# A change to a kernel

A Trainium2 kernel in raw Bass. Each change is traced through the code before it is run; then its result is given, and at the end why.

## The inputs

From the reference program:

~~~python
kernel_name = 'mk_seq_postln_d1_jaxref_r8_235fc1'
_drawn_inputs = setup_inputs
def setup_inputs(seed: int=0):
    np.random.seed(seed)
    _w = jnp.asarray
    def _L0_attn_setup():
        import jax, jax.numpy as jnp
        import numpy as np
        B, N, D, H = (4, 256, 128, 8)
        HD = D // H
        TEMPER = 1.0
        LN_EPS = 1e-05
        def _leaky(x):
            return jnp.where(x > 0, x, 0.01 * x)
        key = jax.random.key(seed)
        ks = jax.random.split(key, 6)
        return {'h': jax.random.normal(ks[0], (B, N, D), dtype=jnp.float32), 'Wl': jax.random.normal(ks[1], (D, D), dtype=jnp.float32) * D ** (-0.5), 'Wr': jax.random.normal(ks[2], (D, D), dtype=jnp.float32) * D ** (-0.5), 'att_l': jax.random.normal(ks[3], (1, HD), dtype=jnp.float32) * HD ** (-0.5), 'att_r': jax.random.normal(ks[4], (1, HD), dtype=jnp.float32) * HD ** (-0.5), 'Wf': jax.random.normal(ks[5], (D, D), dtype=jnp.float32) * D ** (-0.5), 'ln_gamma': jnp.ones((D,), dtype=jnp.float32), 'ln_beta': jnp.zeros((D,), dtype=jnp.float32)}
    _L0_attn_in = _L0_attn_setup()
    def _L0_ffn_setup():
        import jax, jax.numpy as jnp
        import numpy as np
        D_MODEL = 128
        D_HIDDEN = 512
        NUM_BANKS = 16
        NUM_SELECTED = 2
        key = jax.random.key(seed)
        ks = jax.random.split(key, 7)
        s = 0.02
        return {'tensor': jax.random.normal(ks[0], (4, 128, D_MODEL), dtype=jnp.float32), 'Wr': jax.random.normal(ks[1], (D_MODEL, NUM_BANKS), dtype=jnp.float32) * s, 'br': jnp.zeros((NUM_BANKS,), dtype=jnp.float32), 'W1': jax.random.normal(ks[2], (NUM_BANKS, D_MODEL, D_HIDDEN), dtype=jnp.float32) * s, 'b1': jnp.zeros((NUM_BANKS, D_HIDDEN), dtype=jnp.float32), 'W2': jax.random.normal(ks[3], (NUM_BANKS, D_HIDDEN, D_MODEL), dtype=jnp.float32) * s, 'b2': jnp.zeros((NUM_BANKS, D_MODEL), dtype=jnp.float32)}
    _L0_ffn_in = _L0_ffn_setup()
    _d = {'L0_attn_h': _L0_attn_in['h'], 'L0_attn_Wl': _L0_attn_in['Wl'], 'L0_attn_Wr': _L0_attn_in['Wr'], 'L0_attn_att_l': _L0_attn_in['att_l'], 'L0_attn_att_r': _L0_attn_in['att_r'], 'L0_attn_Wf': _L0_attn_in['Wf'], 'L0_attn_ln_gamma': _L0_attn_in['ln_gamma'], 'L0_attn_ln_beta': _L0_attn_in['ln_beta'], 'L0_ffn_Wr': _L0_ffn_in['Wr'], 'L0_ffn_br': _L0_ffn_in['br'], 'L0_ffn_W1': _L0_ffn_in['W1'], 'L0_ffn_b1': _L0_ffn_in['b1'], 'L0_ffn_W2': _L0_ffn_in['W2'], 'L0_ffn_b2': _L0_ffn_in['b2']}
    _x0 = _d['L0_attn_h']
    _d['L0_attn_h'] = jax.random.normal(jax.random.fold_in(jax.random.key(seed), 1), (8, 256, 128), dtype=_x0.dtype)
    del _x0
    return _d
def setup_inputs(seed=0):
    import zlib
    import numpy as np
    out = dict(_drawn_inputs(seed))
    spreads = {'L0_attn_ln_gamma': (1.0, 0.2),
     'L0_attn_ln_beta': (0.0, 0.1),
     'L0_ffn_br': (0.0, 0.619),
     'L0_ffn_b1': (0.0, 0.8),
     'L0_ffn_b2': (0.0, 0.625)}
    factors = {'L0_attn_Wl': 8.0,
     'L0_attn_att_l': 8.0,
     'L0_ffn_Wr': 3.81,
     'L0_ffn_W1': 7.143,
     'L0_ffn_W2': 5.526}
    for name, (base, spread) in spreads.items():
        noise = np.random.default_rng([zlib.crc32(name.encode()), seed]).standard_normal(out[name].shape)
        drawn = base * np.exp(spread * noise) if base else spread * noise
        out[name] = jnp.asarray(drawn.astype(out[name].dtype))
    for name, factor in factors.items():
        out[name] = (out[name] * factor).astype(out[name].dtype)
    return out
~~~

## The kernel

This version passes the check below. Parts that the changes do not touch are left out, as marked.

~~~python
import numpy as np
import concourse.bass as bass
from concourse import mybir
from contextlib import ExitStack
P = 128
B, N, D = 8, 256, 128
H, HD = 8, 16
E, F = 16, 512
TOK = B * N
NT = TOK // P
NLD = 4
TC = NT // NLD
CHUNKS = ((0, 2), (2, 2), (4, 4), (8, 4), (12, 4))
NCH = len(CHUNKS)
EARLY = NCH - 2
CW = TC * P
NHALF = 2
HB = B // NHALF
HW = HB * N
LANES = 32
FC = F // P
K2 = 2
Q = (TOK * K2 + E * (P - 1)) // P
QE = 8
LN_EPS = 1e-5
SLOPE = 0.01
REGION = TOK + P
XROWS = E * REGION
W = D + 2
DEPTH = 4
YROWS = K2 * TOK
DIAG_FROM = 12
GROUPS = ((0, 4), (4, 4), (8, 4), (12, 2), (14, 2))
NG = len(GROUPS)
TABLE_COLS = ((0, QE), (QE, Q))
def columns(widths):
    at, out = 0, {}
    for name, w in widths:
        out[name] = (at, at + w)
        at += w
    return out, at
PCOLS0, PW0 = columns([("wr_t", D), ("wl_t", D), ("att_r", LANES), ("att_l", LANES), ("head_of", H), ("ident", P)])
PCOLS, PW = columns([("wf_t", D), ("gamma", D), ("beta", D), ("gate_w", E), ("gate_b", E)])
CCOLS, CWID = columns([("before", P), ("token", NT), ("iota_e", E), ("part", 1), ("unfilled", 1), ("eps", 1),
# ... lines 45 to 48 left out
    def put(name, a):
        lo, hi = CCOLS[name]
        c[:, lo:hi] = a
# ... lines 52 to 71 left out
def routed_block(nc, h, h_t, first_params, params, consts, w1, w2, b1, b2, out, x_rows, y_rows):
    f32, bf16 = mybir.dt.float32, mybir.dt.bfloat16
    i32, u32 = mybir.dt.int32, mybir.dt.uint32
    ALU, ACT, AX = mybir.AluOpType, mybir.ActivationFunctionType, mybir.AxisListType.X
    ctx = ExitStack()
    with ctx:
        def sb(name, shape, dt=f32):
            return ctx.enter_context(nc.sbuf_tensor(name, shape, dt))
        def sem(name):
            return ctx.enter_context(nc.semaphore(name))
# ... lines 82 to 125 left out
        topi = sb("topi", [P, NT, 8], u32)
        pick = sb("pick", [P, 2, TC, K2, E])
        both = sb("both", [P, NT, E], bf16)
        exin = sb("exin", [P, NT, E + 1])
        exo = sb("exo", [P, NT, E + 1])
        esum = sb("esum", [P, NT])
        g12 = sb("g12", [P, NT * K2])
        rsel = sb("rsel", [P, TC, K2, E])
        slot = sb("slot", [P, NT * K2], i32)
        pad_rows = sb("pad_rows", [P, W])
        cnt = sb("cnt", [E, 2])
# ... lines 137 to 170 left out
        bk = [ctx.enter_context(nc.psum_tensor(f"bank{i}", [P, 512], f32)) for i in range(8)]
# ... lines 172 to 204 left out
        slot_ready, pads_ready, pads_out = sem("slot_ready"), sem("pads_ready"), sem("pads_out")
        dispatched = [sem(f"dispatched{r}") for r in range(2)]
        ntl_ready, off_ready, hot_ready, hot_row_ready, rows_summed, by_q_summed, tiles_ready, by_q_ready, offs_read = (
            sem("ntl_ready"), sem("off_ready"), sem("hot_ready"), sem("hot_row_ready"), sem("rows_summed"),
# ... lines 209 to 225 left out
        def tiles(j):
            return slice(TC * j, TC * (j + 1))
        def span(c):
            t0, n = CHUNKS[c]
            return t0, n, slice(t0, t0 + n)
        def by_tile(a, n):
            return a[:, 0:n * D].rearrange("p (t d) -> p t d", t=n)
        def loop(engine, step, cuts=()):
            full = Q // DEPTH
            for q in range(QE):
                step(q, q % DEPTH, q // DEPTH, 0)
            bounds = (QE // DEPTH,) + tuple(cuts) + (full,)
            for n, (lo, hi) in enumerate(zip(bounds, bounds[1:])):
                if lo < hi:
                    with engine.Fori(lo, hi) as i:
                        for k in range(DEPTH):
                            step(DEPTH * i + k, k, i, n)
            for q in range(DEPTH * full, Q):
                step(q, q % DEPTH, full, len(bounds) - 1)
        def known(q):
            return isinstance(q, int)
        @block.sync
        def _(sp):
            def load_ht(j):
                sp.dma_start(ht_sb[:, j * CW:(j + 1) * CW], h_t[:, j * CW:(j + 1) * CW]).then_inc(ht_in[j], 16)
            def load_h(j):
                sp.dma_start(h_sb[:, tiles(j), :], h[:, tiles(j), :]).then_inc(h_in[j], 16)
# ... lines 253 to 271 left out
            def fetch(q, k, i, part):
                if known(q) and q == 0:
                    sp.wait_ge(tiles_ready, 1)
                    sp.wait_ge(dispatched[0], 16 * K2 * CHUNKS[NCH - 1][0])
                at = sp.value_load(tile_row[0:1, bass.ds(q, 1)], min_val=0, max_val=E * REGION - P)
                if not known(q) or q >= DEPTH:
                    sp.wait_ge(xt_done, q - DEPTH + 1)
                    sp.wait_ge(dst_ready, q - DEPTH + 1)
                sp.dma_start(xg[:, k, :], x_rows[bass.ds(at, P), :]).then_inc(x_in[k], 16)
            for q in range(QE):
                fetch(q, q % DEPTH, q // DEPTH, 0)
            sp.wait_ge(tiles_ready, 2)
            sp.wait_ge(dispatched[1], 16 * K2 * CHUNKS[NCH - 1][1])
            with sp.Fori(QE // DEPTH, Q // DEPTH) as i:
                for k in range(DEPTH):
# ... lines 287 to 294 left out
            for g, (t0, n) in enumerate(GROUPS):
                if g < NG - 1:
                    sp.wait_ge(res_act, g + 1)
                else:
                    sp.wait_ge(res_dve, 1)
                sp.dma_start(out[:, t0:t0 + n, :], res[:, t0:t0 + n, :]).then_inc(out_done, 16)
            sp.wait_ge(out_done, 16 * NG)
        @block.scalar
        def _(act):
# ... lines 304 to 306 left out
            def low(j):
                s, c = j // 2, j % 2
                act.wait_ge(fr_ready, j + 1)
                nc.scalar.activation(leaky_r[:, s, c * CW:(c + 1) * CW], ps_r[c][:, :], ACT.Copy,
                                     scale=SLOPE).then_inc(low_r_ready, 1)
            def rel(j):
                s, c = j // 2, j % 2
                act.wait_ge(fl_ready, j + 1)
                nc.scalar.activation(neg_l[:, s, c * CW:(c + 1) * CW], ps_l[j][:, :], ACT.Relu, scale=-SLOPE)
                nc.scalar.activation(leaky_l[:, s, c * CW:(c + 1) * CW], ps_l[j][:, :],
                                     ACT.Relu).then_inc(pos_l_ready, 1)
            def col_exp(s):
                act.wait_ge(negmax_ready, s + 1)
                nc.scalar.activation(col[:, s, :], ps_sr[:, 0:N], ACT.Exp, bias=negmax[:, s:s + 1],
                                     accum_out=tot[:, s:s + 1]).then_inc(col_ready, 1)
            def row_exp(s):
                act.wait_ge(drop_ready, s + 1)
                nc.scalar.activation(row[:, s, :], drop[:, s, :], ACT.Exp, scale=-1.0)
                nc.scalar.activation(rrow[:, s, :], drop[:, s, :], ACT.Exp).then_inc(row_ready, 1)
            def spread_low(s):
                if s == 0:
                    act.wait_ge(cleared, 1)
                act.wait_ge(g_ready, s + 1)
                for b in range(HB // 2):
                    rows = slice(LANES * b, LANES * (b + 1))
                    ins = nc.scalar.activation(mixer[rows, s, b * D:(b + 1) * D], ps_sr[rows, 0:D], ACT.Copy)
                ins.then_inc(mixer_low, 1)
            def deviation(n, c):
                t0, k, T = span(c)
                act.wait_ge(mv_ready[n], c + 1)
                nc.scalar.activation(dev[:, n, T], mv[:, n, T, 1], ACT.Ln, bias=views["eps"]).then_inc(ln_ready, 1)
                lns[0] += 1
                act.wait_ge(ln_ready, lns[0])
                nc.scalar.activation(rstd[:, n, T], dev[:, n, T], ACT.Exp, scale=-0.5).then_inc(rstd_ready[n], 1)
            lns = [0]
            def dev1(c):
                if c == 0:
                    act.wait_ge(con_in, 16)
                deviation(0, c)
            def norm1(c):
                t0, k, T = span(c)
                act.wait_ge(shift_ready[0], c + 1)
                for t in range(t0, t0 + k):
                    ins = nc.scalar.activation(z_sb[:, t, :], ps_chunk[c][:, (t - t0) * D:(t - t0 + 1) * D], ACT.Identity,
                                               scale=rstd[:, 0, t:t + 1], bias=shift[:, 0, t:t + 1])
                ins.then_inc(z1_ready, 1)
            def dev2(c):
                deviation(1, c)
            def norm2(c):
                t0, k, T = span(c)
                act.wait_ge(shift_ready[1], c + 1)
                for t in range(t0, t0 + k):
                    ins = nc.scalar.activation(x1[:, t, :], v_sb[:, t, :], ACT.Identity, scale=rstd[:, 1, t:t + 1],
                                               bias=shift[:, 1, t:t + 1])
                ins.then_inc(x1_ready, 1)
            def turned(c):
                t0, k, T = span(c)
                act.wait_ge(x1t_ready, c + 1)
                if c >= 2:
                    act.wait_ge(lg_ready, c - 1)
                nc.scalar.activation(x1t[:, c % 2, 0:k * P], ps_chunk[c][:, 0:k * P], ACT.Copy).then_inc(x1t_copied, 1)
            low(0); low(1); rel(0); rel(1); col_exp(0); low(2); low(3); row_exp(0); rel(2); spread_low(0); dev1(0)
            col_exp(1); norm1(0); dev1(1); rel(3); norm1(1); dev2(0); turned(0); dev1(2); norm1(2); turned(1)
            dev2(1); row_exp(1); norm2(0); turned(2); norm2(1); dev2(2); spread_low(1); norm2(2); dev1(3); norm1(3)
            dev1(4); turned(3); dev2(3); norm1(4); norm2(3); turned(4); dev2(4); norm2(4)
            act.wait_ge(exin_ready, 1)
            nc.scalar.activation(exo[:, :, :], exin[:, :, :], ACT.Exp).then_inc(exo_ready, 1)
            held = [act.alloc_register(f"act_bank{k}") for k in range(2)]
            def load_w1(q, k):
                act.reg_load(held[k % 2], bank[0:1, bass.ds(q, 1)])
                e = act.snap(held[k % 2], min_val=0, max_val=E - 1)
                nc.scalar.activation(w1_now[:, k % 2, :], w1_sb[:, bass.ds(e * F, F)], ACT.Copy).then_inc(w1_ready, 1)
            def relu_high(q, k):
                act.wait_ge(up_high, q + 1)
                for c in range(FC // 2, FC):
                    ins = nc.scalar.activation(hid[:, k % 2, c, :], ps_h[1][:, (c % 2) * P:(c % 2 + 1) * P], ACT.Relu,
                                               bias=by_q[:, c, bass.ds(q, 1)])
                ins.then_inc(relu_act, 1)
            act.wait_ge(w_in, 16 * (E // 2 + 1))
            act.wait_ge(tiles_ready, 1)
            load_w1(0, 0)
            def step(q, k, i, part):
                if known(q) and q == 0:
                    act.wait_ge(by_q_ready, 1)
                if known(q) and q == QE - 1:
                    act.wait_ge(by_q_ready, 2)
                    act.wait_ge(gates_ready, 1)
                if not known(q) or q + 1 < Q:
                    load_w1(q + 1, k + 1)
                relu_high(q, k)
                if part == 1:
                    nc.scalar.activation(diag[:, bass.ds(q - DIAG_FROM, 1), :].rearrange("p o d -> p (o d)"),
                                         views["ident"], ACT.Copy, scale=g12[:, bass.ds(q - DIAG_FROM, 1)])
            loop(act, step, (DIAG_FROM // DEPTH, (DIAG_FROM + NT * K2) // DEPTH))
            nc.scalar.activation(std[:, NT:NT + 1], views["eps"], ACT.Sqrt).then_inc(diag_ready, 1)
            def last_dev(g):
                t0, n = GROUPS[g]
                act.wait_ge(last_mv_ready, g + 1)
                nc.scalar.activation(std[:, t0:t0 + n], last_mv[:, t0:t0 + n, 1], ACT.Sqrt,
                                     bias=views["eps"]).then_inc(std_ready, 1)
            def last_norm(g):
                t0, n = GROUPS[g]
                act.wait_ge(last_shift_ready, g + 1)
                for t in range(n):
                    ins = nc.scalar.activation(res[:, t0 + t, :], ps_acc[g][:, t * P:(t + 1) * P], ACT.Identity,
                                               scale=last_rstd[:, t0 + t:t0 + t + 1],
                                               bias=last_shift[:, t0 + t:t0 + t + 1])
                ins.then_inc(res_act, 1)
            last_dev(0)
            for g in range(1, NG):
                last_dev(g)
                last_norm(g - 1)
        @block.gpsimd
        def _(pool):
            nc.gpsimd.memset(ones_bf[:, :], 1.0).then_inc(ones_ready, 1)
            nc.gpsimd.memset(heads[:, :, :, :], 0.0)
            nc.gpsimd.memset(mixer[:, :, :], 0.0).then_inc(cleared, 1)
            nc.gpsimd.memset(pad_rows[:, :], 0.0)
            nc.gpsimd.memset(ones[:, :], 1.0).then_inc(cleared, 1)
            nc.gpsimd.memset(past[:, :], 0.0).then_inc(cleared, 1)
            pool.wait_ge(con_in, 16)
            pool.wait_ge(cleared, 2)
            nc.gpsimd.tensor_copy(pad_rows[:, D:D + 1], views["part"]).then_inc(pads_ready, 1)
            nc.gpsimd.tensor_copy(before_bf[:, :], views["before"]).then_inc(before_ready, 1)
            nc.gpsimd.tensor_copy(x1_rows[:, :, D:D + 1], views["token"].unsqueeze(2)).then_inc(tags_ready, 1)
            def subtract(j):
                s, cols = j // 2, slice(j % 2 * CW, (j % 2 + 1) * CW)
                pool.wait_ge(pos_l_ready, j + 1)
                nc.gpsimd.tensor_tensor(leaky_l[:, s, cols], leaky_l[:, s, cols], neg_l[:, s, cols],
                                        ALU.subtract).then_inc(leaky_l_ready, 1)
            def add_beta(j):
                if j == 0:
                    pool.wait_ge(par_in, 16)
                pool.wait_ge(h_in[j], 16)
                nc.gpsimd.tensor_tensor(h_beta[:, tiles(j), :], h_sb[:, tiles(j), :],
                                        views["beta"].unsqueeze(1).to_broadcast([P, TC, D]),
                                        ALU.add).then_inc(hbeta_ready, 1)
            def dispatch(c):
                t0, n, T = span(c)
                pool.wait_ge(slot_ready, c + 1)
                pool.wait_ge(x1_ready, c + 1)
                if c == 0:
                    pool.wait_ge(tags_ready, 1)
                    pool.wait_ge(pads_out, 16)
                for t in range(t0, t0 + n):
                    for k in range(K2 * t, K2 * (t + 1)):
                        nc.gpsimd.indirect_dma_start(x_rows[:, :],
                                                     bass.IndirectOffsetOnAxis(ap=slot[:, k:k + 1], axis=0),
                                                     x1_rows[:, t, :], None).then_inc(dispatched[c // (NCH - 1)], 16)
            subtract(0); subtract(1); add_beta(0); add_beta(1); add_beta(2); add_beta(3); subtract(2); subtract(3)
            dispatch(0); dispatch(1); dispatch(2); dispatch(3); dispatch(4)
            for q in range(Q):
                pool.wait_ge(yo_ready, q + 1)
                nc.gpsimd.indirect_dma_start(y_rows[:, :], bass.IndirectOffsetOnAxis(ap=dst[:, q:q + 1], axis=0),
                                             yo[:, q % DEPTH, :], None, bounds_check=YROWS - 1,
                                             oob_is_err=False).then_inc(scattered[q % DEPTH], 16)
        @block.vector
        def _(dve):
            links = [0]
            def link(ins):
                links[0] += 1
                ins.then_inc(dve_link, 1)
                dve.wait_ge(dve_link, links[0])
            def leaky(j):
                s, cols = j // 2, slice(j % 2 * CW, (j % 2 + 1) * CW)
                dve.wait_ge(low_r_ready, j + 1)
                nc.vector.tensor_tensor(leaky_r[:, s, cols], ps_r[j % 2][:, :], leaky_r[:, s, cols],
                                        ALU.max).then_inc(leaky_r_ready, 1)
            def scores_r(s):
                dve.wait_ge(sr_ready, s + 1)
                nc.vector.tensor_reduce(negmax[:, s:s + 1], ps_sr[:, 0:N], AX, ALU.max,
                                        negate=True).then_inc(negmax_ready, 1)
            def scores_l(s):
                dve.wait_ge(sl_ready, s + 1)
                if s == 0:
                    dve.wait_ge(negmax_ready, 1)
                link(nc.vector.tensor_scalar(peak[:, s, :], ps_sl[:, 0:N], negmax[:, s:s + 1], None, ALU.subtract))
                nc.vector.scalar_tensor_tensor(drop[:, s, :], peak[:, s, :], negmax[:, s:s + 1], ps_sl[:, 0:N], ALU.add,
                                               ALU.subtract).then_inc(drop_ready, 1)
            def turn_col(s):
                dve.wait_ge(colt_ready, s + 1)
                nc.vector.tensor_copy(col_tok[:, s, :, :, :],
                                      ps_small[:, 0:2 * P].rearrange("p (u b k) -> p u b k", u=2, b=HB)[:, :, :, 0:H]
                                      ).then_inc(col_tok_ready, 1)
            def pool_h(s):
                dve.wait_ge(z_ready, s + 1)
                nc.vector.tensor_copy(pooled[:, s, :], ps_small[:, 256:256 + HB * H]).then_inc(pooled_ready, 1)
            def apart(s):
                dve.wait_ge(c_ready, s + 1)
                if s == 0:
                    dve.wait_ge(cleared, 1)
                nc.vector.tensor_tensor(heads[:, s, :, 0:H],
                                        ps_small[:, 320:320 + HB * H].rearrange("p (b k) -> p b k", b=HB),
                                        views["head_of"].unsqueeze(1).to_broadcast([D, HB, H]),
                                        ALU.mult).then_inc(heads_ready, 1)
            def spread_high(s):
                dve.wait_ge(g_ready, s + 1)
                for b in range(HB // 2, HB):
                    rows = slice(LANES * b, LANES * (b + 1))
                    ins = nc.vector.tensor_copy(mixer[rows, s, b * D:(b + 1) * D], ps_small[rows, 384:384 + D])
                ins.then_inc(mixer_high, 1)
            def scale_(s):
                dve.wait_ge(row_ready, s + 1)
                dve.wait_ge(col_ready, s + 1)
                link(nc.vector.reciprocal(rtot[:, s:s + 1], tot[:, s:s + 1]))
                nc.vector.scalar_tensor_tensor(scale[:, s, :], row[:, s, :], rtot[:, s:s + 1], rrow[:, s, :], ALU.mult,
                                               ALU.mult).then_inc(scale_ready, 1)
            def moments(n, c, source):
                t0, k, T = span(c)
                for t in range(t0, t0 + k):
                    ins = nc.vector.bn_stats(bst[:, n, t, :], source(t))
                link(ins)
                for t in range(t0, t0 + k):
                    ins = nc.vector.bn_aggr(mv[:, n, t, :], bst[:, n, t, :])
                ins.then_inc(mv_ready[n], 1)
            def scaling(n, c):
                t0, k, T = span(c)
                dve.wait_ge(rstd_ready[n], c + 1)
                nc.vector.scalar_tensor_tensor(shift[:, n, T], mv[:, n, T, 0], -1.0, rstd[:, n, T], ALU.mult,
                                               ALU.mult).then_inc(shift_ready[n], 1)
            def moments1(c):
                t0, k, T = span(c)
                dve.wait_ge(fh_ready, c + 1)
                moments(0, c, lambda t: ps_chunk[c][:, (t - t0) * D:(t - t0 + 1) * D])
            def scaling1(c):
                scaling(0, c)
            def affine(c):
                t0, k, T = span(c)
                dve.wait_ge(z1_ready, c + 1)
                if c == 0:
                    dve.wait_ge(par_in, 16)
                link(nc.vector.tensor_tensor(z_sb[:, T, :], z_sb[:, T, :],
                                             views["gamma"].unsqueeze(1).to_broadcast([P, k, D]), ALU.mult))
                dve.wait_ge(hbeta_ready, t0 // TC + 1)
                nc.vector.tensor_tensor(v_sb[:, T, :], z_sb[:, T, :], h_beta[:, T, :], ALU.add).then_inc(v_ready, 1)
            def moments2(c):
                dve.wait_ge(v_ready, c + 1)
                moments(1, c, lambda t: v_sb[:, t, :])
            def scaling2(c):
                scaling(1, c)
            def centre_gate(_):
                dve.wait_ge(gate_sum, 1)
                nc.vector.scalar_tensor_tensor(gate_c[:, :], ps_gate, -1.0 / D, views["gate_w"], ALU.mult,
                                               ALU.add).then_inc(gate_c_ready, 1)
            def logits(c):
                t0, k, T = span(c)
                dve.wait_ge(lg_ready, c + 1)
                dve.wait_ge(rstd_ready[1], c + 1)
                for t in range(t0, t0 + k):
                    ins = nc.vector.scalar_tensor_tensor(lg[:, t, :], ps_lg[:, E * (t - t0):E * (t - t0 + 1)],
                                                         rstd[:, 1, t:t + 1], views["gate_b"], ALU.mult, ALU.add)
                ins.then_inc(lg_read, 1)
                dve.wait_ge(lg_read, c + 1)
                for t in range(t0, t0 + k):
                    ins = nc.vector.max(top[:, t, :], lg[:, t, :])
                link(ins)
                for t in range(t0, t0 + k):
                    ins = nc.vector.max_index(topi[:, t, :], top[:, t, :], lg[:, t, :])
                link(ins)
                if c == 0:
                    dve.wait_ge(con_in, 16)
                link(nc.vector.tensor_tensor(
                    pick[:, c % 2, 0:k, :, :], views["iota_e"].unsqueeze(1).unsqueeze(1).to_broadcast([P, k, K2, E]),
                    topi[:, T, 0:K2].unsqueeze(3).to_broadcast([P, k, K2, E]), ALU.is_equal))
                nc.vector.tensor_tensor(both[:, T, :], pick[:, c % 2, 0:k, 0, :], pick[:, c % 2, 0:k, 1, :],
                                        ALU.add).then_inc(both_ready, 1)
                nc.vector.tensor_copy(x1_rows[:, T, D + 1:D + 2], topi[:, T, 0:1])
            def rank(c):
                t0, k, T = span(c)
                dve.wait_ge(rank_ready, c + 1)
                r = c - EARLY
                ins = nc.vector.tensor_tensor(
                    rsel[:, 0:k, :, :], pick[:, c % 2, 0:k, :, :],
                    ps_rank[:, 0:k * E].rearrange("p (t e) -> p t e", t=k).unsqueeze(2)
                    .to_broadcast([P, k, K2, E]), ALU.mult)
                link(ins)
                if c < NCH - 1:
                    ins = nc.vector.tensor_copy(cnt_all[:, :], ps_rank[0:1, k * E:(k + 1) * E])
                    ins.then_inc(rank_read if r < 0 else cnt_copied, 1)
                nc.vector.tensor_reduce(slot[:, K2 * t0:K2 * (t0 + k)],
                                        rsel[:, 0:k, :, :].rearrange("p t k e -> p (t k) e"), AX,
                                        ALU.max).then_inc(slot_ready, 1)
                if r >= 0:
                    nc.vector.scalar_tensor_tensor(junk_e[:, r, :], ps_count[0:E, :], 1.0, views["ident"][0:E, 0:E],
                                                   ALU.mult, ALU.mult, accum_out=cnt[:, r:r + 1]).then_inc(rank_read, 1)
            def count(r):
                dve.wait_ge(rank_read, EARLY + 1 + r)
                link(nc.vector.scalar_tensor_tensor(junk_e[:, r, :], views[("full_floor", "tile_floor")[r]][0:E, :],
                                                    cnt[:, r:r + 1], ones[0:E, 0:E], ALU.is_lt, ALU.mult,
                                                    accum_out=ntl[:, r:r + 1]))
                if r == 0:
                    nc.vector.tensor_copy(rest[:, r:r + 1], ntl[:, r:r + 1]).then_inc(ntl_ready, 1)
                else:
                    nc.vector.tensor_tensor(rest[:, r:r + 1], ntl[:, r:r + 1], done[:, :],
                                            ALU.subtract).then_inc(ntl_ready, 1)
            def offsets(r):
                lo, hi = TABLE_COLS[r]
                dve.wait_ge(off_ready, r + 1)
                link(nc.vector.tensor_copy(offs[:, r, :], ps_table[r][0:E, 0:2]))
                iota = views["tile"][0:E, lo:hi]
                link(nc.vector.tensor_scalar(from_q[:, lo:hi], iota, offs[:, r, 0:1], None, ALU.is_ge))
                if r == 0:
                    nc.vector.scalar_tensor_tensor(hot[:, lo:hi], iota, offs[:, r, 1:2], from_q[:, lo:hi], ALU.is_lt,
                                                   ALU.mult, accum_out=done[:, :]).then_inc(hot_ready, 1)
                    link(nc.vector.scalar_tensor_tensor(base_row[:, r:r + 1], offs[:, r, 0:1], -float(P),
                                                        views["first_row"][0:E, :], ALU.mult, ALU.add))
                else:
                    nc.vector.scalar_tensor_tensor(hot[:, lo:hi], iota, offs[:, r, 1:2], from_q[:, lo:hi], ALU.is_lt,
                                                   ALU.mult).then_inc(hot_ready, 1)
                    link(nc.vector.tensor_tensor(lead[:, r:r + 1], offs[:, r, 0:1], done[:, :], ALU.subtract))
                    nc.vector.tensor_tensor(last_row[:, :], cnt[:, r:r + 1], views["end_row"][0:E, :], ALU.add)
                    link(nc.vector.scalar_tensor_tensor(base_row[:, r:r + 1], lead[:, r:r + 1], -float(P),
                                                        views["first_row"][0:E, :], ALU.mult, ALU.add))
            def rows(r):
                lo, hi = TABLE_COLS[r]
                rows_q = views["tile_rows"][0:E, lo:hi]
                dve.wait_ge(hot_ready, r + 1)
                if r == 0:
                    link(nc.vector.tensor_scalar(at_row[:, 0, lo:hi], rows_q, base_row[:, r:r + 1], None, ALU.add))
                    nc.vector.tensor_tensor(hot_row[:, 0, lo:hi], at_row[:, 0, lo:hi], hot[:, lo:hi],
                                            ALU.mult).then_inc(hot_row_ready, 1)
                else:
                    nc.vector.tensor_scalar(want[:, lo:hi], rows_q, base_row[:, r:r + 1], None, ALU.add)
                    link(nc.vector.tensor_scalar(at_row[:, 0, lo:hi], rows_q, base_row[:, r:r + 1], last_row[:, :],
                                                 ALU.add, ALU.min))
                    link(nc.vector.scalar_tensor_tensor(at_row[:, 1, lo:hi], at_row[:, 0, lo:hi], float(P),
                                                        want[:, lo:hi], ALU.add, ALU.subtract))
                    nc.vector.tensor_tensor(hot_row[:, :, lo:hi], at_row[:, :, lo:hi],
                                            hot[:, lo:hi].unsqueeze(1).to_broadcast([E, 2, hi - lo]),
                                            ALU.mult).then_inc(hot_row_ready, 1)
            def tables(r):
                lo, hi = TABLE_COLS[r]
                n = hi - lo
                dve.wait_ge(rows_summed, r + 1)
                nc.vector.tensor_copy(tile_row[:, lo:hi], ps_table[r][0:1, 64:64 + n])
                nc.vector.tensor_copy(bank[:, lo:hi], ps_table[r][0:1, 160:160 + n]).then_inc(tiles_ready, 1)
                if r:
                    nc.vector.tensor_scalar(past[:, lo:hi], ps_table[r][:, 64 + n:64 + 2 * n], views["unfilled"],
                                            float(K2 * TOK), ALU.is_lt, ALU.mult)
                nc.vector.tensor_copy(by_q[:, FC, lo:hi], ps_table[r][:, 160:160 + n])
                dve.wait_ge(by_q_summed, r + 1)
                nc.vector.tensor_copy(by_q[:, 0:FC, lo:hi],
                                      ps_byq[r][:, 0:FC * n].rearrange("p (c q) -> p c q", c=FC)
                                      ).then_inc(by_q_ready, 1)
            leaky(0); leaky(1); scores_r(0); leaky(2); turn_col(0); scores_l(0); leaky(3); pool_h(0); apart(0)
            scale_(0); centre_gate(0); spread_high(0); moments1(0); scores_r(1); scaling1(0); moments1(1); affine(0)
            scaling1(1); moments2(0); moments1(2); turn_col(1); scaling2(0); affine(1); scaling1(2); moments2(1)
            scores_l(1); logits(0); affine(2); pool_h(1); rank(0); scaling2(1); moments2(2); apart(1); logits(1)
            scale_(1); spread_high(1); scaling2(2); rank(1); moments1(3); logits(2); scaling1(3); moments1(4)
            rank(2); affine(3); scaling1(4); moments2(3); scaling2(3); logits(3); affine(4); rank(3); moments2(4)
            count(0); logits(4); offsets(0); scaling2(4); rows(0); rank(4); count(1); tables(0); offsets(1); rows(1)
            tables(1)
            nc.vector.tensor_tensor(exin[:, :, 0:E], lg[:, :, :], top[:, :, 0:1].to_broadcast([P, NT, E]), ALU.subtract)
            nc.vector.tensor_tensor(exin[:, :, E:E + 1], top[:, :, 1:2], top[:, :, 0:1],
                                    ALU.subtract).then_inc(exin_ready, 1)
            def gates():
                g = g12[:, :].rearrange("p (t k) -> p t k", k=K2)
                dve.wait_ge(exo_ready, 1)
                link(nc.vector.tensor_reduce(esum[:, :], exo[:, :, 0:E], AX, ALU.add))
                link(nc.vector.reciprocal(g[:, :, 0], esum[:, :]))
                nc.vector.tensor_tensor(g[:, :, 1], exo[:, :, E], g[:, :, 0], ALU.mult).then_inc(gates_ready, 1)
            held = [dve.alloc_register(f"dve_bank{k}") for k in range(2)]
            def copy_xt(q, k):
                dve.wait_ge(xt_done, q + 1)
                nc.vector.tensor_copy(xt[:, k % 2, :], ps_x[:, 0:P]).then_inc(xt_copied, 1)
            def relu_low(q, k, c):
                if c == 0:
                    dve.wait_ge(up_low, q + 1)
                nc.vector.tensor_scalar(hid[:, k % 2, c, :], ps_h[0][:, c * P:(c + 1) * P],
                                        by_q[:, c, bass.ds(q, 1)], 0.0, ALU.add, ALU.max).then_inc(relu_dve, 1)
            def add_b2(q, k, i):
                dve.reg_load(held[k % 2], bank[0:1, bass.ds(q, 1)])
                e = dve.snap(held[k % 2], min_val=0, max_val=E - 1)
                dve.wait_ge(down_done, q + 1)
                if not known(q) or q >= DEPTH:
                    dve.wait_ge(scattered[k], 16 * i)
                nc.vector.tensor_tensor(yo[:, k, :], ps_y[k % 2][:, 0:D], b2_sb[:, bass.ds(e * D, D)],
                                        ALU.add).then_inc(yo_ready, 1)
            def index_first(q, k, n=2):
                if not known(q) or q:
                    dve.wait_ge(dst_ready, q)
                nc.vector.tensor_tensor(first[:, 0:n], tags[:, k:k + n, 1], by_q[:, FC, bass.ds(q, n)],
                                        ALU.is_equal).then_inc(first_link, n)
            def index_row(q, k, n=2):
                dve.wait_ge(first_link, q + n)
                nc.vector.scalar_tensor_tensor(row_no[:, 0:n], first[:, 0:n], float(TOK), tags[:, k:k + n, 0],
                                               ALU.mult, ALU.add).then_inc(row_no_link, n)
            def index(q, k, n=2):
                dve.wait_ge(row_no_link, q + n)
                nc.vector.tensor_tensor(dst[:, bass.ds(q, n)], row_no[:, 0:n], past[:, bass.ds(q, n)],
                                        ALU.add).then_inc(dst_ready, n)
# ... lines 698 to 707 left out
            def step(q, k, i, part):
# ... lines 709 to 712 left out
                more = not known(q) or q + 1 < Q
                n = 2 if not known(q) or q + 2 < Q else 1
                if k % 2:
                    index_first(q + 1, (k + 1) % DEPTH, n)
# ... lines 717 to 726 left out
            def last_moments(g):
                t0, n = GROUPS[g]
                dve.wait_ge(acc_done, g + 1)
                for t in range(n):
                    ins = nc.vector.bn_stats(last_bst[:, t0 + t, :], ps_acc[g][:, t * P:(t + 1) * P])
                link(ins)
                for t in range(n):
                    ins = nc.vector.bn_aggr(last_mv[:, t0 + t, :], last_bst[:, t0 + t, :])
                ins.then_inc(last_mv_ready, 1)
            def last_scale(g):
                t0, n = GROUPS[g]
                dve.wait_ge(std_ready, g + 1)
                link(nc.vector.reciprocal(last_rstd[:, t0:t0 + n], std[:, t0:t0 + n]))
                nc.vector.scalar_tensor_tensor(last_shift[:, t0:t0 + n], last_mv[:, t0:t0 + n, 0], -1.0,
                                               last_rstd[:, t0:t0 + n], ALU.mult, ALU.mult).then_inc(last_shift_ready, 1)
# ... lines 742 to 753 left out
        def _(pe):
            ident = views["ident"]
            def right(j):
                if j == 0:
                    pe.wait_ge(wr_in, 16)
                pe.wait_ge(ht_in[j], 16)
                if j >= 2:
                    pe.wait_ge(leaky_r_ready, j - 1)
                nc.tensor.matmul(ps_r[j % 2][:, :], views["wr_t"], ht_sb[:, j * CW:(j + 1) * CW], start=True,
                                 stop=True).then_inc(fr_ready, 1)
            def left(j):
                if j == 0:
                    pe.wait_ge(par0_in, 16)
                pe.wait_ge(ht_in[j], 16)
                if j >= 2:
                    pe.wait_ge(leaky_r_ready, j + 1)
                nc.tensor.matmul(ps_l[j][:, :], views["wl_t"], ht_sb[:, j * CW:(j + 1) * CW], start=True,
                                 stop=True).then_inc(fl_ready, 1)
            def scores_r(s):
                if s:
                    pe.wait_ge(mixer_low, s)
                pe.wait_ge(leaky_r_ready, 2 * s + 2)
                for b in range(HB):
                    ins = nc.tensor.matmul(ps_sr[LANES * b:LANES * (b + 1), 0:N], views["att_r"],
                                           leaky_r[:, s, b * N:(b + 1) * N], start=True, stop=True,
                                           tile_position=(0, LANES * b))
                ins.then_inc(sr_ready, 1)
            def scores_l(s):
                if s:
                    pe.wait_ge(drop_ready, s)
                pe.wait_ge(leaky_l_ready, 2 * s + 2)
                for b in range(HB):
                    ins = nc.tensor.matmul(ps_sl[LANES * b:LANES * (b + 1), 0:N], views["att_l"],
                                           leaky_l[:, s, b * N:(b + 1) * N], start=True, stop=True,
                                           tile_position=(0, LANES * b))
                ins.then_inc(sl_ready, 1)
            def turn_col(s):
                if s:
                    pe.wait_ge(heads_ready, s)
                pe.wait_ge(col_ready, s + 1)
                for u in range(2):
                    ins = nc.tensor.transpose(ps_small[:, u * P:(u + 1) * P], col[:, s, u * P:(u + 1) * P], ident)
                ins.then_inc(colt_ready, 1)
            def pool_h(s):
                for u in range(2):
                    pe.wait_ge(h_in[2 * s + u], 16)
                pe.wait_ge(col_tok_ready, s + 1)
                for b in range(HB):
                    for u in range(2):
                        ins = nc.tensor.matmul(ps_small[:, 256 + H * b:256 + H * (b + 1)],
                                               h_sb[:, 2 * TC * s + TC * u + b, :], col_tok[:, s, u, b, :],
                                               start=u == 0, stop=u == 1)
                ins.then_inc(z_ready, 1)
            def apart(s):
                pe.wait_ge(pooled_ready, s + 1)
                nc.tensor.matmul(ps_small[:, 320:320 + HB * H], views["wr_t"], pooled[:, s, :], start=True,
                                 stop=True).then_inc(c_ready, 1)
            def cross(s):
                if s == 0:
                    pe.wait_ge(par_in, 16)
                else:
                    pe.wait_ge(mixer_high, s)
                pe.wait_ge(heads_ready, s + 1)
                stacked = heads[:, s, :, :].rearrange("d b k -> d (b k)")
                nc.tensor.matmul(ps_sr[:, 0:D], stacked, views["wf_t"], start=True, stop=True)
                nc.tensor.matmul(ps_small[:, 384:384 + D], stacked, views["wf_t"], start=True,
                                 stop=True).then_inc(g_ready, 1)
            def carry_h(c):
                t0, k, T = span(c)
                pe.wait_ge(par0_in, 16)
                pe.wait_ge(h_in[t0 // TC], 16)
                if c == 1:
                    pe.wait_ge(pos_l_ready, 2)
                if c in (2, 3):
                    pe.wait_ge(pos_l_ready, c + 1)
                if c == 4:
                    pe.wait_ge(drop_ready, 2)
                nc.tensor.matmul(ps_chunk[c][:, 0:k * D].rearrange("p (t d) -> p t d", t=k), ident, h_sb[:, T, :],
                                 start=True, stop=False)
            def mix(c):
                t0, k, T = span(c)
                s, u, b0 = t0 // (NT // NHALF), t0 // TC % 2, t0 % TC
                pe.wait_ge(mixer_low, s + 1)
                pe.wait_ge(mixer_high, s + 1)
                pe.wait_ge(scale_ready, s + 1)
                nc.tensor.matmul(ps_chunk[c][:, 0:k * D], scale[:, s, u * P:(u + 1) * P],
                                 mixer[:, s, b0 * D:(b0 + k) * D], start=False, stop=True).then_inc(fh_ready, 1)
            def sum_gate(_):
                pe.wait_ge(cleared, 2)
                pe.wait_ge(par_in, 16)
                pe.wait_ge(pos_l_ready, 1)
                nc.tensor.matmul(ps_gate, ones[:, :], views["gate_w"], start=True, stop=True).then_inc(gate_sum, 1)
            def turn(c):
                t0, k, T = span(c)
                pe.wait_ge(v_ready, c + 1)
                for t in range(k):
                    ins = nc.tensor.transpose(ps_chunk[c][:, t * P:(t + 1) * P], v_sb[:, t0 + t, :], ident)
                ins.then_inc(x1t_ready, 1)
            def logits(c):
                t0, k, T = span(c)
                if c:
                    pe.wait_ge(rank_read, c)
                else:
                    pe.wait_ge(gate_c_ready, 1)
                pe.wait_ge(x1t_copied, c + 1)
                for t in range(k):
                    ins = nc.tensor.matmul(ps_lg[:, E * t:E * (t + 1)], x1t[:, c % 2, t * P:(t + 1) * P],
                                           gate_c[:, :], start=True, stop=True)
                ins.then_inc(lg_ready, 1)
            def rank(c):
                t0, k, T = span(c)
                if c == 0:
                    pe.wait_ge(con_in, 16)
                    pe.wait_ge(before_ready, 1)
                    pe.wait_ge(cleared, 2)
                pe.wait_ge(lg_read, c + 1)
                if c == 0:
                    nc.tensor.matmul(ps_rank[:, 0:E * (k + 1)], ones[0:1, :],
                                     views["row0"][0:1, :].unsqueeze(1).to_broadcast([1, k + 1, E]), start=True,
                                     stop=False, skip_group_check=True)
                else:
                    pe.wait_ge(rank_read, c)
                    if c > EARLY:
                        pe.wait_ge(cnt_copied, 1)
                    nc.tensor.matmul(ps_rank[:, 0:E * (k + 1)], ones[0:1, :],
                                     cnt_all[:, :].unsqueeze(1).to_broadcast([1, k + 1, E]), start=True, stop=False,
                                     skip_group_check=True)
                pe.wait_ge(both_ready, c + 1)
                for t in range(k):
                    nc.tensor.matmul(ps_rank[:, E * (t + 1):E * (k + 1)], ones_bf[:, :],
                                     both[:, t0 + t, :].unsqueeze(1).to_broadcast([P, k - t, E]),
                                     start=False, stop=False, skip_group_check=True)
                nc.tensor.matmul(ps_rank[:, 0:E * k].rearrange("p (t e) -> p t e", t=k), before_bf[:, :], both[:, T, :],
                                 start=False, stop=True, skip_group_check=True).then_inc(rank_ready, 1)
            def offsets(r):
                pe.wait_ge(ntl_ready, r + 1)
                if r:
                    pe.wait_ge(tiles_ready, r)
                    pe.wait_ge(by_q_ready, r)
                nc.tensor.matmul(ps_table[r][0:E, 0:1], views["to_bank"][0:E, :], rest[:, r:r + 1], start=True, stop=True)
                nc.tensor.matmul(ps_table[r][0:E, 1:2], views["upto_bank"][0:E, :], rest[:, r:r + 1], start=True,
                                 stop=True).then_inc(off_ready, 1)
            def rows(r):
                lo, hi = TABLE_COLS[r]
                n = hi - lo
                pe.wait_ge(hot_row_ready, r + 1)
                for u in range(1 + r):
                    nc.tensor.matmul(ps_table[r][:, 64 + u * n:64 + (u + 1) * n], ones[0:E, :], hot_row[:, u, lo:hi],
                                     start=True, stop=True)
                nc.tensor.matmul(ps_table[r][:, 160:160 + n], views["bank_no"][0:E, :], hot[:, lo:hi], start=True,
                                 stop=True).then_inc(rows_summed, 1)
            def tables(r):
                lo, hi = TABLE_COLS[r]
                n = hi - lo
                pe.wait_ge(b_in, 16)
                pe.wait_ge(hot_ready, r + 1)
                for c in range(FC):
                    ins = nc.tensor.matmul(ps_byq[r][:, c * n:(c + 1) * n], b1_sb[:, c * P:(c + 1) * P], hot[:, lo:hi],
                                           start=True, stop=True)
                ins.then_inc(by_q_summed, 1)
            def small(bank, n):
                for _ in range(n):
                    nc.tensor.matmul(bank[0:LANES, 0:LANES], ones_bf[:, 0:LANES], ones_bf[:, 0:LANES], start=True,
                                     stop=True)
            def lead_in(n):
                pe.wait_ge(ones_ready, 1)
                small(ps_sl, n)
            right(0); right(1); left(0); left(1); scores_r(0); right(2); carry_h(0); right(3); turn_col(0)
            scores_l(0); left(2); pool_h(0); carry_h(1); apart(0); sum_gate(0); cross(0); carry_h(2); mix(0)
            scores_r(1); mix(1); left(3); mix(2); turn_col(1); turn(0); scores_l(1); logits(0); turn(1); pool_h(1)
            rank(0); turn(2); apart(1); logits(1); carry_h(3); cross(1); rank(1); mix(3); logits(2); carry_h(4)
            mix(4); rank(2); turn(3); logits(3); rank(3); turn(4); logits(4); offsets(0); rank(4); tables(0)
            rows(0); offsets(1); tables(1); rows(1)
            held = [pe.alloc_register(f"pe_bank{k}") for k in range(2)]
            def turn_x(q, k, i):
                pe.wait_ge(x_in[k % DEPTH], 16 * (i + 1))
                if not known(q) or q:
                    pe.wait_ge(xt_copied, q)
                nc.tensor.transpose(ps_x[:, 0:P], xg[:, k % DEPTH, 0:D], ident).then_inc(xt_done, 1)
            def up(q, k):
                pe.wait_ge(xt_copied, q + 1)
                pe.wait_ge(w1_ready, q + 1)
                for c in range(FC):
                    half = c // 2
                    if not known(q) or q:
                        if c == 0:
                            pe.wait_ge(relu_dve, 2 * q)
                        if c == FC // 2:
                            pe.wait_ge(relu_act, q)
                    ins = nc.tensor.matmul(ps_h[half][:, (c % 2) * P:(c % 2 + 1) * P],
                                           w1_now[:, k % 2, c * P:(c + 1) * P], xt[:, k % 2, :], start=True,
                                           stop=True)
                    if c % 2:
                        ins.then_inc((up_low, up_high)[half], 1)
            def down(q, k):
                e = pe.snap(held[k % 2], min_val=0, max_val=E - 1)
                pe.wait_ge(relu_dve, 2 * (q + 1))
                for c in range(FC):
                    if c == FC // 2:
                        pe.wait_ge(relu_act, q + 1)
                    ins = nc.tensor.matmul(ps_y[k % 2][:, 0:D], hid[:, k % 2, c, :],
                                           w2_sb[:, bass.ds(e * F + c * P, P)], start=c == 0, stop=c == FC - 1)
                ins.then_inc(down_done, 1)
            pe.wait_ge(w_in, 16 * (E // 2 + 1))
            pe.wait_ge(by_q_ready, 2)
            turn_x(0, 0, 0)
            turn_x(1, 1, 0)
            up(0, 0)
            def step(q, k, i, part):
                if not known(q) or q + 2 < Q:
                    turn_x(q + 2, k + 2, i + (k + 2) // DEPTH)
                if not known(q) or q + 1 < Q:
                    up(q + 1, k + 1)
                pe.reg_load(held[k % 2], bank[0:1, bass.ds(q, 1)])
                down(q, k)
            loop(pe, step)
            for g, (t0, n) in enumerate(GROUPS):
                if g == 3:
                    pe.wait_ge(relu_dve, 2 * Q)
                    pe.wait_ge(relu_act, Q)
                nc.tensor.matmul(ps_acc[g][:, 0:n * P].rearrange("p (t d) -> p t d", t=n), ident, x1[:, t0:t0 + n, :],
                                 start=True, stop=False)
            pe.wait_ge(diag_ready, 1)
            for g, (t0, n) in enumerate(GROUPS):
                pe.wait_ge(ya_in[t0 // TC], 16)
                for t in range(n):
                    nc.tensor.matmul(ps_acc[g][:, t * P:(t + 1) * P], diag[:, K2 * (t0 + t), :], ya[:, t0 + t, :],
                                     start=False, stop=False)
                pe.wait_ge(yb_in[t0 // TC], 16)
                for t in range(n):
                    ins = nc.tensor.matmul(ps_acc[g][:, t * P:(t + 1) * P], diag[:, K2 * (t0 + t) + 1, :],
                                           yb[:, t0 + t, :], start=False, stop=t == n - 1)
                ins.then_inc(acc_done, 1)
def kernel(L0_attn_h, L0_attn_Wl, L0_attn_Wr, L0_attn_att_l, L0_attn_att_r, L0_attn_Wf, L0_attn_ln_gamma,
           L0_attn_ln_beta, L0_ffn_Wr, L0_ffn_br, L0_ffn_W1, L0_ffn_b1, L0_ffn_W2, L0_ffn_b2):
    import concourse.bacc as bacc
    from concourse.bass_utils import run_bass_kernel_spmd
    a = [np.asarray(x) for x in (L0_attn_h, L0_attn_Wl, L0_attn_Wr, L0_attn_att_l, L0_attn_att_r, L0_attn_Wf,
                                 L0_attn_ln_gamma, L0_attn_ln_beta, L0_ffn_Wr, L0_ffn_br, L0_ffn_W1, L0_ffn_b1,
                                 L0_ffn_W2, L0_ffn_b2)]
    h, wl, wr, att_l, att_r, wf, gamma, beta, gw, gb, w1, b1, w2, b2 = a
    def rows(v):
        return np.broadcast_to(v.reshape(1, -1), (P, v.size))
    def head_lanes(v):
        lanes = np.zeros((D, LANES), np.float32)
        for lane in range(LANES):
            k = lane % H
            lanes[HD * k:HD * (k + 1), lane] = v.reshape(-1)
        return lanes
    head_of = (np.arange(D)[:, None] // HD == np.arange(H)[None]).astype(np.float32)
    ins = {
        "h": h.reshape(NHALF, HB, 2, P, D).transpose(3, 0, 2, 1, 4).reshape(P, NT, D),
        "h_t": h.reshape(TOK, D).T,
        "first_params": np.concatenate([wr.T, wl.T, head_lanes(att_r), head_lanes(att_l), head_of, np.eye(P, dtype=np.float32)],
                                       axis=1),
        "params": np.concatenate([wf.T, rows(gamma), rows(beta), gw, rows(gb)], axis=1),
        "consts": shape_constants(),
        "w1": w1.transpose(1, 0, 2).reshape(D, E * F),
        "w2": w2.reshape(E, FC, P, D).transpose(2, 0, 1, 3).reshape(P, E * F),
        "b1": b1.reshape(E, F),
        "b2": rows(b2),
    }
    ins = {k: np.ascontiguousarray(v) for k, v in ins.items()}
    nc = bacc.Bacc("TRN2", target_bir_lowering=False, num_devices=1)
    aps = [nc.dram_tensor(k, v.shape, mybir.dt.from_np(v.dtype), kind="ExternalInput").ap() for k, v in ins.items()]
    out = nc.dram_tensor("out", (P, NT, D), mybir.dt.float32, kind="ExternalOutput").ap()
    x_rows = nc.dram_tensor("x_rows", (XROWS, W), mybir.dt.float32, kind="Internal").ap()
    y_rows = nc.dram_tensor("y_rows", (YROWS, D), mybir.dt.float32, kind="Internal").ap()
# ... lines 1022 to 1026 left out
~~~

## The check

Each version is built for the chip and then run in the instruction-level simulator with its race detector on. The run must end, and the outputs must be finite and agree with the reference within bounds. A version can fail by a data race, a semaphore race, a deadlock, NaN or inf, wrong values, a read of memory that it has not written, or a refusal by the build. The simulator fills memory that was never written with NaN and refuses most reads of bytes that still belong to an earlier tile. The race detector takes semaphore waits and drains, with what follows from them, as order. Queue order serves between TensorE's matmuls and transposes, except in the row-tile case below; on another engine it does not order a compute instruction's write after an earlier compute instruction's read, whatever the distance. It also counts as data races, when nothing orders them, two engines on one PSUM bank and 32-partition quadrant, reads included; two matmuls from different row tiles of one tiling mode into one bank and quadrant; and two Pool instructions in which different Q7 cores both read or both write the same 16 partitions, the cores being counted from each operand's start partition. A wait on an engine's compute instruction covers its earlier compute instructions. Most reads of SBUF or PSUM bytes last written under another tensor's name are refused, padding included.

## Change 1, to the kernel above

~~~diff
--- before.py
+++ after.py
@@ -441,6 +441,7 @@
                 nc.gpsimd.tensor_tensor(h_beta[:, tiles(j), :], h_sb[:, tiles(j), :],
                                         views["beta"].unsqueeze(1).to_broadcast([P, TC, D]),
                                         ALU.add).then_inc(hbeta_ready, 1)
+            t_last = CHUNKS[NCH - 1][0]
             def dispatch(c):
                 t0, n, T = span(c)
                 pool.wait_ge(slot_ready, c + 1)
@@ -450,6 +451,9 @@
                     pool.wait_ge(pads_out, 16)
                 for t in range(t0, t0 + n):
                     for k in range(K2 * t, K2 * (t + 1)):
+                        before_last = k - 2 if c < NCH - 1 else k - 2 - K2 * t_last
+                        if before_last > 0:
+                            pool.wait_ge(dispatched[c // (NCH - 1)], 16 * (before_last + 1))
                         nc.gpsimd.indirect_dma_start(x_rows[:, :],
                                                      bass.IndirectOffsetOnAxis(ap=slot[:, k:k + 1], axis=0),
                                                      x1_rows[:, t, :], None).then_inc(dispatched[c // (NCH - 1)], 16)
~~~

### Trace

1. The diff has two hunks. Hunk one adds the Python constant `t_last = CHUNKS[NCH - 1][0]`, which is 12, in the Pool block. Hunk two adds, inside `dispatch`, the number `before_last` and, where it is positive, `pool.wait_ge(dispatched[c // (NCH - 1)], 16 * (before_last + 1))` before each indirect scatter into `x_rows`. The semaphores touched are `dispatched[0]` and `dispatched[1]`. No buffer, bank, shape or index of an operand changes.

2. Who increments and who waits. NCH = 5, so `c // (NCH - 1)` is 0 for c = 0..3 and 1 for c = 4. Chunks 0..3 cover tiles 0..11, so k = 0..23 and `dispatched[0]` ends at 24 * 16 = 384. Chunk 4 covers tiles 12..15, so k = 24..31 and `dispatched[1]` ends at 8 * 16 = 128. The printed old waits are in `fetch` and before the SP loop: `16 * K2 * CHUNKS[NCH - 1][0]` = 16 * 2 * 12 = 384, and `16 * K2 * CHUNKS[NCH - 1][1]` = 16 * 2 * 4 = 128. Both ask for the full total of their semaphore, which only one set of increments can give.

3. The new waits, first trips. k = 0, 1, 2: `before_last` is -2, -1, 0, so no wait, and three scatters are issued. k = 3 (c = 0, t = 1): `before_last` = 1, wait `dispatched[0]` >= 32. At that point three scatters have been issued, able to bring 48. k = 4 (c = 1): wait 48 with four issued, worth 64. A middle trip, k = 12 (c = 2, t = 6): wait 176 with 12 issued, worth 192. Last on this semaphore, k = 23: wait 352 with 23 issued, worth 368.

4. The second semaphore. k = 24, 25, 26 give -2, -1, 0 after the subtraction of K2 * 12 = 24, so no wait. k = 27: `before_last` = 1, wait `dispatched[1]` >= 32 with three issued. k = 31: wait 96 with seven issued, worth 112. The index arithmetic is consistent with the first semaphore.

5. Can a wait hang? Each threshold is 16 below what Pool has already issued when it waits, and the issued scatters need nothing further from Pool. `slot_ready`, `x1_ready`, `tags_ready` and `pads_out` are waited for before them, as before. Every threshold is therefore reached, and the extra stalls on Pool feed no cycle: the later scatters of `dst` come after all dispatches in both versions. Deadlock is out.

6. Which increments meet the wait at k = 3? Is the value 32 produced by scatters 0 and 1 only? Scatter 2 is also in flight and increments the same `dispatched[0]`, with no wait between its issue and those of 0 and 1. The Trainium skill, "DMA: Bandwidth & Descriptors", says a SWDGE transfer's 16 increments come one from each of 16 engines that finish independently, and that when two DMAs in flight share one semaphore a threshold for the earlier can be passed with the later one's early increments. So 32 may be made of 16 from scatter 0, 10 from scatter 1 and 6 from scatter 2. Issue on the Pool queue gives no completion order.

7. Does an earlier wait remove the ambiguity later? At k = 4 the wait for 48 has 0, 1, 2, 3 issued; the wait at k = 3 ensured neither that 0 nor 1 was whole. Scatter 3's increments can stand in for missing ones of 2. Every later trip leaves one scatter's worth of slack in the same way, so the ambiguity repeats through k = 23 and again from k = 27 to 31. Nothing printed closes it. A wait at the full issued total would be unambiguous; these are 16 short by construction.

8. Does data depend on these waits? The scatters read `x1_rows` and `slot`, whose producers are ordered by the existing waits, and SP's reads of `x_rows` still sit behind 384 and 128. The values therefore stay right even when the new waits pass early. The remaining DMA semaphores in print follow the other habit: `x_in[k]` and `scattered[k]` are one per slot, and `out_done` is awaited at 16 * NG.

9. Weighing. Data, values, bounds and build legality are undisturbed; `wait_ge` on Pool is an ordinary operation. The fault is structural and met first at k = 3: a partial-count wait on a semaphore that several unordered DMAs increment, which is a wait that different increments can meet. The forecast is a semaphore race; the remaining doubt is whether the detector credits Pool's single queue with completion order.

Verdict before the run: it fails with a semaphore race (chance of passing: 10 in 100).

### Result

The version failed with a semaphore race.

~~~text
SemaphoreRace: Pool (I-977) waits for semaphore $166 dispatched0 >= 32, which can be met by Pool (I-968) (incremented it to 16), Pool (I-971) (incremented it to 32) and also by Pool (I-971) (incremented it to 32), Pool (I-974) (incremented it to 48): on hardware the wait may pass after either.
~~~

## Trying a fix

Step 6 found it: I-968, I-971 and I-974 are scatters 0, 1 and 2, all issued before I-977 waits for `dispatched0` >= 32. The repair must count every scatter issued on the semaphore; waiting before every second scatter supplies that and still lets two overlap.

~~~diff
--- before.py
+++ after.py
@@ -452,7 +452,7 @@
                 for t in range(t0, t0 + n):
                     for k in range(K2 * t, K2 * (t + 1)):
-                        before_last = k - 2 if c < NCH - 1 else k - 2 - K2 * t_last
-                        if before_last > 0:
-                            pool.wait_ge(dispatched[c // (NCH - 1)], 16 * (before_last + 1))
+                        issued = k if c < NCH - 1 else k - K2 * t_last
+                        if issued > 0 and issued % 2 == 0:
+                            pool.wait_ge(dispatched[c // (NCH - 1)], 16 * issued)
                         nc.gpsimd.indirect_dma_start(x_rows[:, :],
                                                      bass.IndirectOffsetOnAxis(ap=slot[:, k:k + 1], axis=0),
~~~

Before local scatters 2, 4, 6 and so on, the threshold equals all increments issued on that semaphore, 32, 64, 96, and the next scatter is ordered after the wait. At most two scatters are in flight. Totals stay 384 and 128, so SP's waits hold, and no semaphore is added. No count outruns what Pool has issued, so a deadlock is not expected. The left-out lines are the remaining doubt, and a small one, since they passed before. Chance of passing: 95 in 100.

The patched version passed the check.

The pass confirms that a wait for everything issued on a semaphore, as step 7 said, removes the race; the patched version was not run on a chip. The patch cures the fault and holds the scatters of each semaphore to two in flight, but on one semaphore each pair now drains before the next starts, so the rolling overlap is given up. "At most two scatters are in flight" is true only of one semaphore at a time: no wait for a scatter's completion stands between scatters 22 and 23 on `dispatched[0]` and scatters 24 and 25 on `dispatched[1]`, so four can be in flight there. "The repair must count every scatter issued on the semaphore" is too strong: one semaphore per slot, as `scattered[q % DEPTH]` has, is another way.

## Why change 1 failed

The deciding rule is in the message, and the Trainium skill's DMA page agrees: sixteen engines finish independently, and a later DMA's early increments can fill an earlier one's count. Before the change, the printed waits on these semaphores asked only for the full totals, 384 and 128.

On a chip (not run) the wait could pass early, but only the checker objects to this use. No access relies on the added wait: the passing kernel issues the same scatters without it, and the reads of `x_rows` still stand behind 384 and 128.

The trace in hindsight. The forecast was right. Step 6 decided it, and it holds. The counts of step 3 recompute: k = 12 waits for 176 with 192 issued, k = 23 for 352 with 368; so does that of step 4, k = 31 for 96 with 112. The result settles the doubt left in step 9: for this wait the checker does not take Pool's queue order as completion order of the scatters' increments. The later ambiguous waits of step 7 were not reached by the message, and its remark about the full issued total is borne out by the patched version. No deciding step rested on left-out lines.

To carry over. When a change adds a wait that paces DMAs on a semaphore they share, compare its threshold with everything already issued on that semaphore. A threshold below that total, with no earlier wait or explicit drain on Pool separating the DMAs, can be met by different increments.
